# A change to a kernel

A Trainium2 kernel in raw Bass. Each change is traced through the code before it is run; then its result is given, and at the end why.

## The inputs

From the reference program:

~~~python
kernel_name = 'mk_prb_d1_jaxref_r4_0bb327'
_drawn_inputs = setup_inputs
def setup_inputs(seed: int=0):
    np.random.seed(seed)
    _w = jnp.asarray
    def _L0_attn_setup():
        import jax, jax.numpy as jnp
        import numpy as np
        H = 16
        SEG = 512
        DIL = 8
        BLOCK_M = 64
        key = jax.random.key(seed)
        k1, k2, k3 = jax.random.split(key, 3)
        B, M, D = (2, 2048, 256)
        x = jax.random.normal(k1, (B, M, D), dtype=jnp.float32)
        Wqkv = jax.random.normal(k2, (3 * D, D), dtype=jnp.float32) * 0.02
        Wout = jax.random.normal(k3, (D, D), dtype=jnp.float32) * 0.02
        return {'x': x, 'Wqkv': Wqkv, 'Wout': Wout}
    _L0_attn_in = _L0_attn_setup()
    def _L0_ffn_setup():
        import jax, jax.numpy as jnp
        import numpy as np
        HIDDEN = 256
        INTER = 1024
        key = jax.random.key(seed)
        k1, k2, k3, k4, k5 = jax.random.split(key, 5)
        hidden_states = jax.random.normal(k1, (4, 512, HIDDEN), dtype=jnp.float32)
        W1 = jax.random.normal(k2, (HIDDEN, INTER), dtype=jnp.float32) * (1.0 / np.sqrt(HIDDEN))
        b1 = jax.random.normal(k3, (INTER,), dtype=jnp.float32) * 0.02
        W2 = jax.random.normal(k4, (INTER, HIDDEN), dtype=jnp.float32) * (1.0 / np.sqrt(INTER))
        b2 = jax.random.normal(k5, (HIDDEN,), dtype=jnp.float32) * 0.02
        return {'hidden_states': hidden_states, 'W1': W1, 'b1': b1, 'W2': W2, 'b2': b2}
    _L0_ffn_in = _L0_ffn_setup()
    _d = {'L0_attn_x': _L0_attn_in['x'], 'L0_attn_Wqkv': _L0_attn_in['Wqkv'], 'L0_attn_Wout': _L0_attn_in['Wout'], 'L0_ffn_W1': _L0_ffn_in['W1'], 'L0_ffn_b1': _L0_ffn_in['b1'], 'L0_ffn_W2': _L0_ffn_in['W2'], 'L0_ffn_b2': _L0_ffn_in['b2']}
    _x0 = _d['L0_attn_x']
    _d['L0_attn_x'] = jax.random.normal(jax.random.fold_in(jax.random.key(seed), 1), (16, 1024, 256), dtype=_x0.dtype)
    del _x0
    return _d
def setup_inputs(seed=0):
    import zlib
    import numpy as np
    out = dict(_drawn_inputs(seed))
    spreads = {}
    factors = {'L0_attn_Wqkv': 5.357, 'L0_attn_Wout': 5.332, 'L0_ffn_b1': 4.93, 'L0_ffn_b2': 3.541}
    for name, (base, spread) in spreads.items():
        noise = np.random.default_rng([zlib.crc32(name.encode()), seed]).standard_normal(out[name].shape)
        drawn = base * np.exp(spread * noise) if base else spread * noise
        out[name] = jnp.asarray(drawn.astype(out[name].dtype))
    for name, factor in factors.items():
        out[name] = (out[name] * factor).astype(out[name].dtype)
    return out
~~~

## The kernel

This version passes the check below. Parts that the changes do not touch are left out, as marked.

~~~python
from contextlib import ExitStack
import concourse.bass as bass
from concourse import mybir
F32 = mybir.dt.float32
F32R = mybir.dt.float32r
ALU = mybir.AluOpType
ACT = mybir.ActivationFunctionType
AX = mybir.AxisListType
P = 128
H = 16
HD = 16
SEG = 512
DIL = 8
BLOCK_M = 64
KEYS = SEG // DIL
T = SEG // P
NB = SEG // BLOCK_M
PB = P // NB
PAIRS = H // 2
PW = 2 * HD
PR = 3 * PW
QUADS = 2
D = H * HD
DH = D // P
EPS = 1e-5
GUARD = 1e-10
def ln_attention_ffn(nc, x, wq_t, wkv_t, wout_t, w1, b1, w2, b2, out):
    NSEG = x.shape[0] * x.shape[1] // SEG
    INTER = w1.shape[1]
    NH = INTER // P
    SCALE = float(HD) ** -0.5
    HBUF = 4
# ... lines 33 to 40 stand in the diff
    x_key_rows = x.rearrange("b (k i) d -> (b k) i d", i=DIL)[:, 0]
    out_rows = out.rearrange("b (s p t) d -> (b s) p t d", p=P, t=T)
    with ExitStack() as ctx:
        def sb(name, shape, dt):
            return ctx.enter_context(nc.sbuf_tensor(name, shape, dt))
        def sem(name):
            return ctx.enter_context(nc.semaphore(name))
        identity = sb("identity", [P, P], F32)
        k_mask_t = sb("k_mask_t", [P, P], F32)
        k_mask = sb("k_mask", [P, P], F32)
        minus_half = sb("minus_half", [P, T + 1], F32)
        eps = sb("eps", [P, T + 1], F32)
        b1_cols = sb("b1_cols", [P, NH], F32)
        b2_rows = sb("b2_rows", [P, D], F32)
        wq = [sb(f"wq_{n}", [P, DH, D], F32R) for n in ("hi", "lo")]
        wkv = [sb(f"wkv_{n}", [P, DH, 2 * D], F32R) for n in ("hi", "lo")]
        wout = [sb(f"wout_{n}", [P, DH, D], F32R) for n in ("hi", "lo")]
        w1s = [sb(f"w1_{n}", [P, DH, INTER], F32R) for n in ("hi", "lo")]
        w2s = [sb(f"w2_{n}", [P, NH, D], F32R) for n in ("hi", "lo")]
        x_raw = sb("x_raw", [P, 2, T, D], F32)
        x_keys = sb("x_keys", [P, D], F32)
        x_b2 = sb("x_b2", [P, 2, T, D], F32)
        stats = sb("stats", [P, T + 1, 6], F32)
        mean_var = sb("mean_var", [P, T + 1, 2], F32)
        var_eps = sb("var_eps", [P, T + 1], F32)
        rstd = sb("rstd", [P, T + 1], F32)
        xn = sb("xn", [P, T, D], F32)
        xn_keys = sb("xn_keys", [P, D], F32)
# ... lines 69 to 80 stand in the diff
        den = sb("den", [P, QUADS * D * SEG // (HD * QUADS * P)], F32)
        rden = sb("rden", [P, QUADS * D * SEG // (HD * QUADS * P)], F32)
        rden_rows = sb("rden_rows", [P, QUADS, SEG], F32)
        den_dram = nc.dram_tensor("den_dram", [P // PW, 2, QUADS, SEG], F32).ap()
        rden_dram = nc.dram_tensor("rden_dram", [P // PW, 2, QUADS, SEG], F32).ap()
        att = sb("att", [P, QUADS, SEG], F32)
        att_part = [sb(f"att_{n}", [P, 2, QUADS, SEG], F32R) for n in ("hi", "lo")]
        h_full = sb("h_full", [P, HBUF, SEG], F32)
        h_part = [sb(f"h_{n}", [P, HBUF, SEG], F32R) for n in ("hi", "lo")]
        y = sb("y", [P, 2, T, D], F32)
        w1_raw = w_exp[:].rearrange("p a b -> p (a b)")[:, 0:DH * INTER].rearrange("p (c n) -> p c n", c=DH)
        w2_raw = w_exp[:].rearrange("p a b -> p (a b)")[:, DH * INTER:].rearrange("p (c n) -> p c n", c=NH)
        wkv_raw = y[:].rearrange("p a b c -> p (a b c)")[:, 0:2 * DH * D].rearrange("p (c n) -> p c n", c=DH)
        wq_raw = y[:].rearrange("p a b c -> p (a b c)")[:, 2 * DH * D:3 * DH * D].rearrange("p (c n) -> p c n", c=DH)
# ... lines 95 to 107 stand in the diff
        w2_loaded = sem("w2_loaded")
        identity_zero = sem("identity_zero")
        consts_made = sem("consts_made")
        masks_zero = sem("masks_zero")
        masks_made = sem("masks_made")
        k_mask_psum = sem("k_mask_psum")
        w_hi = sem("w_hi")
        w_lo = sem("w_lo")
        x_loaded = [sem(f"x_loaded{i}") for i in range(2)]
        x_keys_loaded = sem("x_keys_loaded")
        x_b2_ready = sem("x_b2_ready")
        stats_part = sem("stats_part")
        stats_ready = sem("stats_ready")
        var_ready = sem("var_ready")
        rstd_ready = sem("rstd_ready")
        xn_ready = sem("xn_ready")
        xn_keys_ready = sem("xn_keys_ready")
        xkey_psum = sem("xkey_psum")
        xkey_hi = sem("xkey_hi")
        xkey_lo = sem("xkey_lo")
        kv_psum = sem("kv_psum")
        kv_ready = sem("kv_ready")
        kt_psum = sem("kt_psum")
        k_ready = sem("k_ready")
        xt_psum = sem("xt_psum")
        xt_hi = sem("xt_hi")
        xt_lo = sem("xt_lo")
# ... lines 135 to 141 stand in the diff
        s_psum = sem("s_psum")
        max_ready = sem("max_ready")
        s_shifted = sem("s_shifted")
        w_ready = sem("w_ready")
        pv_psum = sem("pv_psum")
        num_den_ready = sem("num_den_ready")
        den_out = sem("den_out")
        den_in = sem("den_in")
        den_guarded = sem("den_guarded")
        num_merged = sem("num_merged")
        rden_out = sem("rden_out")
        rden_rows_in = sem("rden_rows_in")
        rden_ready = sem("rden_ready")
        att_ready = sem("att_ready")
# ... lines 156 to 165 left out
        def past(count):
            return max(count, 0) if isinstance(count, int) else count
        def iterations(eng, first_step, step):
# ... lines 169 to 173 left out
            with eng.Fori(1, NSEG // 2 - 2) as half:
                step(half * 2, 0, True, True, True, True)
                step(half * 2 + 1, 1, True, True, True, True)
            for s in range(NSEG - 4, NSEG):
                fixed(s)
        def tiles(par):
            return T + 1 - par
        def tile_steps(s, ffn):
            if isinstance(s, int) and s == -1:
                return {i: i for i in range(LAG, EARLY)}, {i: i - LAG for i in range(LAG, EARLY)}
            if isinstance(s, int) and s == 0:
                return {LAG + 2 + i: EARLY + LAG + i for i in range(NH - EARLY - LAG)}, \
                       {LAG + 2 + i: EARLY - LAG + i for i in range(NH - EARLY)}
            if not ffn:
                return {}, {}
            return {i: i for i in range(LAG, NH)}, {i: i - LAG for i in range(LAG, NH)}
        def tail_tiles(s, attention):
            if isinstance(s, int) and s < 0:
                return 0, [(0, 1), (EARLY, EARLY + 1)][s + 2]
            return s + 1, (0, 1) if attention else ()
        splits = [(wkv_raw, wkv, wqkv_loaded, 32), (wq_raw, wq, wqkv_loaded, 32), (w1_raw, w1s, w1_loaded, 16),
                  (w2_raw, w2s, w2_loaded, 80), (wout_raw, wout, w2_loaded, 80)]
        def f32(tile):
            return tile.bitcast(F32)
        block = ctx.enter_context(nc.Block())
        @block.sync
        def _(sp):
            def load_x(seg, par):
                sp.dma_start(x_raw[:, par], x_rows[seg]).then_inc(x_loaded[par], 16)
            def load_keys(seg):
                sp.dma_start(x_keys[:], x_key_rows[bass.ds(seg * KEYS, P)]).then_inc(x_keys_loaded, 16)
            def first_step():
                load_keys(0)
                load_x(0, 0)
                sp.dma_start(wq_raw, wq_t.rearrange("(c p) n -> p c n", p=P)).then_inc(wqkv_loaded, 16)
                sp.dma_start(wkv_raw, wkv_t.rearrange("(c p) n -> p c n", p=P)).then_inc(wqkv_loaded, 16)
                sp.dma_start(w1_raw, w1.rearrange("(c p) n -> p c n", p=P)).then_inc(w1_loaded, 16)
                sp.dma_start(w2_raw, w2.rearrange("(c p) n -> p c n", p=P)).then_inc(w2_loaded, 16)
                wout_heads = wout_t.rearrange("(c j a d) n -> c a j d n", c=DH, a=2, d=HD)
                for c in range(DH):
                    for a in range(2):
                        sp.dma_start(wout_raw[a::2, c], wout_heads[c, a]).then_inc(w2_loaded, 16)
# ... lines 216 to 236 stand in the diff
                    sp.dma_start(den_dram[:, a], num_den[1 - a::PW, :, a]).then_inc(den_out, 16)
            def den_spread(s):
                sp.wait_ge(den_out, (s + 1) * 32)
                sp.dma_start(den[:], den_dram.rearrange("j a q (c n) -> (j a q c) n", c=P // H)).then_inc(den_in, 16)
                sp.dma_start(num_den[1::2, :, 0], num_den[1::2, :, 1]).then_inc(num_merged, 16)
            def rden_to_dram(s):
                sp.wait_ge(rden_ready, s + 1)
                sp.dma_start(rden_dram.rearrange("j a q (c n) -> (j a q c) n", c=P // H), rden[:]).then_inc(rden_out, 16)
            def rden_spread(s):
                sp.wait_ge(rden_out, (s + 1) * 16)
                for j in range(P // PW):
                    sp.dma_start(rden_rows[PW * j:PW * (j + 1)].rearrange("p q n -> p (q n)"),
                                 rden_dram[j].rearrange("a q n -> a (q n)").unsqueeze(0).to_broadcast([HD, 2, QUADS * SEG])
                                 ).then_inc(rden_rows_in, 16)
            def step(s, par, ffn, attention, norm, load):
                if ffn:
                    rden_to_dram(s)
                if load:
                    sp.wait_ge(x_b2_ready, s + 2)
                    sp.wait_ge(xn_ready, s + 2)
                    load_x(s + 3, 1 - par)
                if load and par == 1:
                    sp.wait_ge(xn_keys_ready, s + 3)
# ... lines 260 to 276 stand in the diff
            iterations(sp, first_step, step)
            for par in range(2):
                sp.wait_ge(y_stored[par], 16 * (NSEG // 2))
        @block.gpsimd
        def _(pool):
            pool.memset(minus_half[:], -0.5).then_inc(consts_made, 1)
            pool.memset(eps[:], EPS).then_inc(consts_made, 1)
            pool.memset(identity[:], 0.0).then_inc(identity_zero, 1)
            pool.wait_ge(identity_zero, 1)
            pool.affine_select(out=identity[:], in_=identity[:], compare_op=ALU.not_equal, fill=1.0,
                               base=0, pattern=[[-1, P]], channel_multiplier=1).then_inc(consts_made, 1)
            def inverse_deviation(s, par):
                pool.wait_ge(stats_ready, s + 1)
                pool.wait_ge(xn_ready, past(s))
# ... lines 291 to 296 left out
            def hidden_lo(s, i):
                n = s * NH + i
                pool.wait_ge(h_ready, n + 1)
                pool.wait_ge(h_hi, n + 1)
                pool.wait_ge(h_used, past(n - HBUF + 1))
                pool.tensor_tensor(h_part[1][:, i % HBUF], h_full[:, i % HBUF], f32(h_part[0][:, i % HBUF]),
                                   ALU.subtract).then_inc(h_lo, 1)
            def attention_out(s, quad):
                pool.wait_ge(rden_rows_in, (s + 1) * 64)
                pool.wait_ge(num_merged, (s + 1) * 16)
                pool.wait_ge(att_hi, past((s - 1) * QUADS + quad + 1))
                pool.tensor_tensor(att[:, quad], num_den[:, quad, 0], rden_rows[:, quad], ALU.mult).then_inc(att_ready, 1)
            def attention_lo(s, quad, par):
                pool.wait_ge(att_ready, s * QUADS + quad + 1)
                pool.wait_ge(att_hi, s * QUADS + quad + 1)
                pool.tensor_tensor(att_part[1][:, par, quad], att[:, quad], f32(att_part[0][:, par, quad]),
                                   ALU.subtract).then_inc(att_lo, 1)
            def residual(s, par):
                if isinstance(s, int) and s == -1:
                    pool.wait_ge(const_loaded, 32)
                pool.wait_ge(x_loaded[1 - par], (s + par) * 8 + 16)
                pool.wait_ge(y_ready, past(s * YB))
                pool.tensor_tensor(x_b2[:, 1 - par], x_raw[:, 1 - par],
                                   b2_rows[:].unsqueeze(1).to_broadcast([P, T, D]), ALU.add).then_inc(x_b2_ready, 1)
            def step(s, par, ffn, attention, norm, load):
                first, _ = tile_steps(s, ffn)
                for i in range(LAG, NH):
                    if i in first:
                        hidden_lo(past(s), first[i])
                    if i == 2 and attention:
                        residual(s, par)
                if ffn:
                    for quad in range(QUADS):
                        attention_out(s, quad)
                    for quad in range(QUADS):
                        attention_lo(s, quad, par)
                segment, tail = tail_tiles(s, attention)
# ... lines 334 to 337 left out
            def first_step():
                inverse_deviation(0, 0)
                for i in range(LAG):
# ... lines 341 to 344 left out
        def _(act):
            def split_hi(n):
                raw, parts, loaded, count = splits[n]
                act.wait_ge(loaded, count)
                act.copy(parts[0][:], raw).then_inc(w_hi, 1)
            def hidden(s, i):
                n = s * NH + i
                if isinstance(n, int) and n == 0:
                    act.wait_ge(const_loaded, 32)
                act.wait_ge(h_psum, n + 1)
                act.wait_ge(h_lo, past(n - HBUF + 1))
                act.wait_ge(h_used, past(n - HBUF + 1))
                act.activation(h_part[0][:, i % HBUF], h_bank[i % 2][:], ACT.Relu,
                               bias=b1_cols[:, i:i + 1]).then_inc(h_hi, 1)
# ... lines 359 to 367 stand in the diff
                act.copy(att_part[0][:, par, quad], att[:, quad]).then_inc(att_hi, 1)
            def attention_drain(s, quad):
# ... lines 370 to 386 stand in the diff
            def pair_keys_hi(s, par):
                act.wait_ge(k_ready, s + 3)
                act.copy(k_part[0][:], k_full[:, par]).then_inc(k_hi, 1)
            def first_step():
                for n in range(2):
                    split_hi(n)
                keys_hi(-2)
                transposed_hi(-2, 0)
                split_hi(2)
                queries_hi(-2, 0)
                pair_keys_hi(-2, 0)
                queries_hi(-2, 1)
                for n in range(3, len(splits)):
                    split_hi(n)
                for i in range(LAG):
                    hidden(0, i)
# ... lines 403 to 414 stand in the diff
                    hidden(s, NH - 1)
                if attention:
                    exponential(s, PAIRS - 3)
                if attention:
                    exponential(s, PAIRS - 2)
                if norm:
                    pair_keys_hi(s, par)
                if attention:
                    exponential(s, PAIRS - 1)
                if norm:
                    for m in range(DH):
                        queries_hi(s, m)
                if ffn:
                    for quad in range(QUADS):
                        attention_hi(s, quad, par)
                if attention:
                    attention_drain(s, 0)
                segment, tail = tail_tiles(s, attention)
                for i in tail:
                    hidden(segment, i)
                if attention:
                    attention_drain(s, 1)
            iterations(act, first_step, step)
        @block.vector
        def _(dve):
            def split_lo(n):
                raw, parts, loaded, count = splits[n]
                dve.wait_ge(loaded, count)
                dve.wait_ge(w_hi, n + 1)
                dve.tensor_tensor(parts[1][:], raw, f32(parts[0][:]), ALU.subtract).then_inc(w_lo, 1)
            dve.memset(k_mask_t[:], 0.0).then_inc(masks_zero, 1)
            dve.memset(v[:].rearrange("p s n d -> p (s n d)"), 1.0).then_inc(masks_zero, 1)
            dve.wait_ge(masks_zero, 2)
            for b in range(2):
                rows = slice(b * KEYS, (b + 1) * KEYS)
# ... lines 450 to 456 stand in the diff
                    op = dve.bn_stats(stats[:, t], x_raw[:, par, t])
                if par == 0:
                    dve.wait_ge(x_keys_loaded, s * 8 + 16)
                    op = dve.bn_stats(stats[:, T], x_keys[:])
                op.then_inc(stats_part, 1)
            def mean_variance(s, par):
                for t in range(tiles(par)):
                    op = dve.bn_aggr(mean_var[:, t], stats[:, t])
                op.then_inc(stats_ready, 1)
            def statistics_done(s):
                dve.wait_ge(stats_part, s + 1)
                dve.wait_ge(var_ready, past(s))
            def normalise_keys(s):
                dve.wait_ge(stats_ready, s + 1)
                dve.wait_ge(rstd_ready, s + 1)
                dve.wait_ge(xkey_psum, past(s))
                dve.tensor_scalar(xn_keys[:], x_keys[:], mean_var[:, T, 0:1], rstd[:, T:T + 1],
# ... lines 474 to 488 stand in the diff
                                      k_mask[:].rearrange("p (a k) -> p a k", a=2).unsqueeze(1).to_broadcast(
                                          [P, DH, 2, KEYS]), ALU.mult).then_inc(k_ready, 1)
            def normalise(s, par):
                dve.wait_ge(stats_ready, s + 1)
                dve.wait_ge(rstd_ready, s + 1)
                dve.wait_ge(xt_psum, past(s * DH))
                for t in range(T):
                    op = dve.tensor_scalar(xn[:, t], x_raw[:, par, t], mean_var[:, t, 0:1], rstd[:, t:t + 1],
# ... lines 497 to 512 stand in the diff
                dve.tensor_scalar(den[:], den[:], GUARD, None, ALU.add).then_inc(den_guarded, 1)
                dve.wait_ge(den_guarded, s + 1)
                dve.wait_ge(rden_out, past(s * 16))
                dve.reciprocal(rden[:], den[:]).then_inc(rden_ready, 1)
# ... lines 517 to 523 stand in the diff
                dve.tensor_tensor(k_part[1][:], k_full[:, par], f32(k_part[0][:]), ALU.subtract).then_inc(k_lo, 1)
                for m in range(DH):
                    dve.wait_ge(q_hi, (s + 2) * DH + m + 1)
                    dve.tensor_tensor(q_part[1][:, m], h_bank[m][:], f32(q_part[0][:, m]),
                                      ALU.subtract).then_inc(q_lo, 1)
            def pair_values(s, par):
                dve.wait_ge(kv_ready, s + 3)
                dve.wait_ge(pv_psum, past((s + 1) * QUADS))
                for a in range(2):
                    dve.tensor_copy(
                        v[a * KEYS:(a + 1) * KEYS, par].rearrange("p n (d a) -> p n d a", a=2)[:, :, :, a],
                        kv[par * KEYS:(par + 1) * KEYS, D:].rearrange("p (n a d) -> p n a d", a=2, d=HD)[:, :, a, :]
# ... lines 536 to 558 stand in the diff
                    statistics(s + 3, 1 - par)
                    statistics_done(s + 3)
                if norm:
                    pair_values(s, par)
                if load:
                    mean_variance(s + 3, 1 - par)
                if ffn:
                    dve.wait_ge(x_b2_ready, s + 1)
                    dve.wait_ge(y_stored[par], past((s - par) * 8))
                    for b in range(YB):
                        dve.wait_ge(y_psum, s * YB + b + 1)
                        dve.tensor_tensor(y[:, par, 2 * b:2 * b + 2],
                                          y_bank[b][:].rearrange("p (t d) -> p t d", t=2),
                                          x_b2[:, par, 2 * b:2 * b + 2], ALU.add).then_inc(y_ready, 1)
            def first_step():
# ... lines 574 to 576 left out
                normalise_keys(0)
                normalise(0, 0)
                split_lo(0)
                split_lo(1)
                keys_lo(-2)
                transposed_lo(-2, 0)
                drain_kv(-2)
                split_lo(2)
                mask_k(-2)
# ... lines 586 to 594 left out
        def _(pe):
            def three_products(ps, pairs, start, stop, alone=True):
                for c, (stationary, moving) in enumerate(pairs):
                    for n, (a, b) in enumerate(((0, 0), (0, 1), (1, 0))):
                        mm = pe.matmul(ps, stationary[a], moving[b], start=start and c == 0 and n == 0,
                                       stop=stop and c == len(pairs) - 1 and n == 2, skip_group_check=not alone)
                return mm
            def first_product_waits(s, i, attention=True):
                n = s * NH + i
                if isinstance(n, int) and n == 0:
                    pe.wait_ge(w_lo, 3)
                if isinstance(n, int) and n < 2:
                    pe.wait_ge(q_lo, i + 1)
                elif isinstance(n, int) and n in (EARLY, EARLY + 1):
                    pe.wait_ge(q_lo, 2 * DH)
                elif i < 2 and attention:
                    pe.wait_ge(q_lo, (s + 1) * DH + i + 1)
                elif i >= 2:
                    pe.wait_ge(h_ready, n - 1)
            def first_product_chunk(i, par, c):
                return three_products(h_bank[i % 2][:],
                                      [([w[:, c, i * P:(i + 1) * P] for w in w1s], [x_[:, par, c] for x_ in xt])],
                                      c == 0, c == DH - 1)
            def first_product(s, i, par, attention=True):
                first_product_waits(s, i, attention)
                for c in range(DH):
                    mm = first_product_chunk(i, par, c)
                mm.then_inc(h_psum, 1)
            def second_product(s, i, tokens=range(T)):
                n = s * NH + i
                if isinstance(s, int) and s == 0 and i == 0:
# ... lines 626 to 629 left out
                for t in tokens:
                    if i == 0 and t % 2 == 0:
                        pe.wait_ge(y_ready, past((s - 1) * YB + t // 2 + 1))
                    mm = three_products(y_bank[t // 2][:, (t % 2) * D:(t % 2 + 1) * D],
                                        [([h[:, i % HBUF, t * P:(t + 1) * P] for h in h_part],
                                          [w[:, i, :] for w in w2s])], i == 0 and t % 2 == 0, False, alone=False)
                if T - 1 in tokens:
                    mm.then_inc(h_used, 1)
            def output_product(s, par):
                pe.wait_ge(att_hi, (s + 1) * QUADS)
                pe.wait_ge(att_lo, (s + 1) * QUADS)
                for t in range(T):
                    mm = three_products(y_bank[t // 2][:, (t % 2) * D:(t % 2 + 1) * D],
                                        [([a[:, par, m, t * P:(t + 1) * P] for a in att_part],
                                          [w[:, m, :] for w in wout]) for m in range(DH)],
# ... lines 645 to 685 stand in the diff
                    pe.wait_ge(w_lo, 2)
                pe.wait_ge(xt_hi, (s + 3) * DH)
                pe.wait_ge(xt_lo, (s + 3) * DH)
                if isinstance(s, int) and s == -1:
                    pe.wait_ge(h_ready, EARLY)
                else:
                    pe.wait_ge(h_ready, past(s * NH + NH - 1 + m))
# ... lines 693 to 744 stand in the diff
                    weighted_values(s, 0, par)
                segment, tail = tail_tiles(s, attention)
                if tail:
                    first_product(segment, tail[0], 1 - par if attention else par, norm)
# ... lines 749 to 755 stand in the diff
                    weighted_values(s, 1, par)
                if ffn:
# ... lines 758 to 764 stand in the diff
                keys_values(-2)
                queries(-2, 0, 0)
                transpose_k(-2)
                queries(-2, 0, 1)
                for i in range(LAG):
                    first_product(0, i, 0)
            iterations(pe, first_step, step)
def kernel(L0_attn_x, L0_attn_Wqkv, L0_attn_Wout, L0_ffn_W1, L0_ffn_b1, L0_ffn_W2, L0_ffn_b2):
    import numpy as np
    import concourse.bacc as bacc
    from concourse.bass_utils import run_bass_kernel_spmd
    wqkv = np.asarray(L0_attn_Wqkv)
    arrays = {
        "x": np.asarray(L0_attn_x),
        "wq_t": wqkv[:D].T,
        "wkv_t": wqkv[D:].T,
        "wout_t": np.asarray(L0_attn_Wout).T,
        "w1": np.asarray(L0_ffn_W1),
        "b1": np.asarray(L0_ffn_b1).reshape(-1, P).T,
# ... lines 784 to 794 left out
~~~

## The check

Each version is built for the chip and then run in the instruction-level simulator with its race detector on. The run must end, and the outputs must be finite and agree with the reference within bounds. A version can fail by a data race, a semaphore race, a deadlock, NaN or inf, wrong values, a read of memory that it has not written, or a refusal by the build. The simulator fills memory that was never written with NaN and refuses most reads of bytes that still belong to an earlier tile.

## Change 1, to the kernel above

~~~diff
--- before.py
+++ after.py
@@ -33,8 +33,7 @@
     LAG = 2
     EARLY = 5
     YB = 2
-    PAIR_ORDER = [half * (PAIRS // 2) + j for j in range(PAIRS // 2) for half in range(DH)]
-    PACKED = 16 * 6
+    GROUP = PAIRS // DH
     assert D == 256 and x.shape[2] == D and NSEG % 2 == 0 and NH == PAIRS and 2 * KEYS == P
     assert T == 4 and PB * NB == P
     x_rows = x.rearrange("b (s p t) d -> (b s) p t d", p=P, t=T)
@@ -69,12 +68,10 @@
         xt = [sb(f"xt_{n}", [P, 2, DH, SEG], F32R) for n in ("hi", "lo")]
         xkey = [sb(f"xkey_{n}", [P, DH, P], F32R) for n in ("hi", "lo")]
         q_part = [sb(f"q_{n}", [P, DH, SEG], F32R) for n in ("hi", "lo")]
-        q_pack = sb("q_pack", [P, PAIRS, SEG], F32R)
         kv = sb("kv", [P, 2 * D], F32)
         v = sb("v", [P, 2, PAIRS, PW], F32)
         k_full = sb("k_full", [P, 2, DH, P], F32)
         k_part = [sb(f"k_{n}", [P, DH, P], F32R) for n in ("hi", "lo")]
-        k_pack = sb("k_pack", [P, PAIRS, P], F32R)
         s_max = sb("s_max", [P, PAIRS, NB], F32)
         w_exp = sb("w_exp", [P, PAIRS, SEG], F32)
         num_den = sb("num_den", [P, QUADS, 2, SEG], F32)
@@ -95,13 +92,13 @@
         wout_raw = y[:].rearrange("p a b c -> p (a b c)")[:, 3 * DH * D:].rearrange("p (c n) -> p c n", c=DH)
         def bank(name):
             return ctx.enter_context(nc.psum_tensor(name, [P, SEG], F32))
-        misc_banks = ctx.enter_context(nc.psum_tensor("misc", [P, 2, SEG], F32))
-        misc = [misc_banks[:, i] for i in range(2)]
         h_bank = [bank(f"h_bank{i}") for i in range(2)]
-        s_bank = [bank(f"s_bank{i}") for i in range(2)]
+        s_banks = ctx.enter_context(nc.psum_tensor("s_banks", [P, GROUP, SEG], F32))
+        s_bank = [s_banks[:, i] for i in range(GROUP)]
+        xt_bank = s_bank[0:2]
+        pv_bank = [s_banks[:, 2:4], s_banks[:, 0:2]]
+        key_bank = (s_bank[3], s_bank[2])
         y_bank = [bank(f"y_bank{i}") for i in range(YB)]
-        def key_banks(s):
-            return (s_bank[0], s_bank[1]) if isinstance(s, int) and s == -2 else (misc[1], misc[0])
         const_loaded = sem("const_loaded")
         wqkv_loaded = sem("wqkv_loaded")
         w1_loaded = sem("w1_loaded")
@@ -135,7 +132,6 @@
         q_psum = sem("q_psum")
         q_hi = sem("q_hi")
         q_lo = sem("q_lo")
-        pair_packed = [sem(f"pair_packed{j}") for j in range(PAIRS // 2)]
         v_ready = sem("v_ready")
         k_hi = sem("k_hi")
         k_lo = sem("k_lo")
@@ -216,21 +212,6 @@
                 sp.dma_start(b1_cols[:], b1).then_inc(const_loaded, 16)
                 sp.dma_start(b2_rows[:], b2.partition_broadcast(P)).then_inc(const_loaded, 16)
                 load_x(1, 1)
-                for j in range(PAIRS // 2):
-                    pack(-2, j)
-            def pack(s, j):
-                if j == 0:
-                    sp.wait_ge(k_hi, s + 3)
-                    sp.wait_ge(k_lo, s + 3)
-                for r, part in enumerate((0, 0, 1)):
-                    sp.dma_start(f32(k_pack[PW * r:PW * (r + 1), j::PAIRS // 2, :]),
-                                 f32(k_part[part][PW * j:PW * (j + 1)])).then_inc(pair_packed[j], 16)
-                if j == 0:
-                    sp.wait_ge(q_hi, (s + 3) * DH)
-                    sp.wait_ge(q_lo, (s + 3) * DH)
-                for r, part in enumerate((0, 1, 0)):
-                    sp.dma_start(f32(q_pack[PW * r:PW * (r + 1), j::PAIRS // 2, :]),
-                                 f32(q_part[part][PW * j:PW * (j + 1)])).then_inc(pair_packed[j], 16)
             def den_to_dram(s):
                 sp.wait_ge(num_den_ready, (s + 1) * QUADS)
                 for a in range(2):
@@ -260,17 +241,9 @@
                     load_keys(s + 3)
                 if ffn:
                     rden_spread(s)
-                if norm:
-                    pack(s, 0)
-                    pack(s, 1)
                 if attention:
                     den_to_dram(s + 1)
-                if norm:
-                    pack(s, 2)
-                if attention:
                     den_spread(s + 1)
-                if norm:
-                    pack(s, 3)
                 if ffn:
                     sp.wait_ge(y_ready, (s + 1) * YB)
                     sp.dma_start(out_rows[s], y[:, par]).then_inc(y_stored[par], 16)
@@ -359,9 +332,8 @@
                 act.activation(h_full[:, i % HBUF], h_bank[i % 2][:], ACT.Relu,
                                bias=b1_cols[:, i:i + 1]).then_inc(h_ready, 1)
             def exponential(s, n):
-                pair = PAIR_ORDER[n]
                 act.wait_ge(s_shifted, (s + 1) * PAIRS + n + 1)
-                act.activation(w_exp[:, pair], w_exp[:, pair], ACT.Exp).then_inc(w_ready, 1)
+                act.activation(w_exp[:, n], w_exp[:, n], ACT.Exp).then_inc(w_ready, 1)
             def attention_hi(s, quad, par):
                 act.wait_ge(att_ready, s * QUADS + quad + 1)
                 act.wait_ge(y_psum, past((s - 1) * YB))
@@ -370,17 +342,17 @@
                 n = (s + 1) * QUADS + quad + 1
                 act.wait_ge(pv_psum, n)
                 act.wait_ge(att_ready, past(n - QUADS))
-                act.copy(num_den[:, quad], misc_banks[:]).then_inc(num_den_ready, 1)
+                act.copy(num_den[:, quad], pv_bank[quad]).then_inc(num_den_ready, 1)
             def keys_hi(s):
                 act.wait_ge(xkey_psum, s + 4)
                 act.wait_ge(kv_psum, past(s + 2))
                 act.copy(xkey[0][:].rearrange("p c k -> p (c k)"),
-                         key_banks(s)[0][:, 0:DH * P]).then_inc(xkey_hi, 2)
+                         key_bank[0][:, 0:DH * P]).then_inc(xkey_hi, 2)
             def transposed_hi(s, par):
                 act.wait_ge(h_psum, past((s + 1) * NH))
                 for c in range(DH):
                     act.wait_ge(xt_psum, (s + 2) * DH + c + 1)
-                    act.copy(xt[0][:, par, c], misc[c][:]).then_inc(xt_hi, 1)
+                    act.copy(xt[0][:, par, c], xt_bank[c]).then_inc(xt_hi, 1)
             def queries_hi(s, m):
                 act.wait_ge(q_psum, (s + 2) * DH + m + 1)
                 act.copy(q_part[0][:, m], h_bank[m][:]).then_inc(q_hi, 1)
@@ -403,12 +375,12 @@
             def step(s, par, ffn, attention, norm, load):
                 first, _ = tile_steps(s, ffn)
                 for i in range(LAG, NH - 1):
-                    if i == 3 and norm and par == 0:
-                        keys_hi(s)
                     if attention:
                         exponential(s, i - LAG)
                     if i in first:
                         hidden(past(s), first[i])
+                if norm and par == 0:
+                    keys_hi(s)
                 if norm:
                     transposed_hi(s, par)
                 if NH - 1 in first:
@@ -450,7 +422,7 @@
                 dve.memset(k_mask_t[rows].rearrange("p (a b d) -> p a b d", b=2, d=HD)[:, :, b, :],
                            SCALE).then_inc(masks_made, 1)
             dve.wait_ge(k_mask_psum, 1)
-            dve.tensor_copy(k_mask[:], s_bank[1][:, 0:P]).then_inc(masks_made, 1)
+            dve.tensor_copy(k_mask[:], s_bank[2][:, 0:P]).then_inc(masks_made, 1)
             def statistics(s, par):
                 dve.wait_ge(x_loaded[par], (s - par) * 8 + 16)
                 for t in range(T):
@@ -474,15 +446,15 @@
                                   ALU.subtract, ALU.mult).then_inc(xn_keys_ready, 2)
             def keys_lo(s):
                 dve.wait_ge(xkey_hi, s + 4)
-                dve.tensor_tensor(xkey[1][:].rearrange("p c k -> p (c k)"), key_banks(s)[0][:, 0:DH * P],
+                dve.tensor_tensor(xkey[1][:].rearrange("p c k -> p (c k)"), key_bank[0][:, 0:DH * P],
                                   f32(xkey[0][:]).rearrange("p c k -> p (c k)"),
                                   ALU.subtract).then_inc(xkey_lo, 2)
             def drain_kv(s):
                 dve.wait_ge(kv_psum, s + 4)
-                dve.tensor_copy(kv[:], key_banks(s)[1][:]).then_inc(kv_ready, 2)
+                dve.tensor_copy(kv[:], key_bank[1][:]).then_inc(kv_ready, 2)
             def mask_k(s):
                 dve.wait_ge(kt_psum, s + 4)
-                kt = key_banks(s)[0][:, 0:DH * P].rearrange("p (c s k) -> p c s k", c=DH, s=2)
+                kt = key_bank[0][:, 0:DH * P].rearrange("p (c s k) -> p c s k", c=DH, s=2)
                 for seg in range(2):
                     dve.tensor_tensor(k_full[:, seg].rearrange("p c (a k) -> p c a k", a=2),
                                       kt[:, :, seg].unsqueeze(2).to_broadcast([P, DH, 2, KEYS]),
@@ -497,16 +469,15 @@
                                            ALU.subtract, ALU.mult)
                 op.then_inc(xn_ready, 1)
             def shift_scores(s, n):
-                pair = PAIR_ORDER[n]
-                ps = s_bank[n % 2][:].rearrange("p (t n i) -> p t n i", t=T, n=NB)
+                ps = s_bank[n % GROUP].rearrange("p (t n i) -> p t n i", t=T, n=NB)
                 dve.wait_ge(s_psum, (s + 1) * PAIRS + n + 1)
-                dve.tensor_reduce(s_max[:, pair], ps.rearrange("p t n i -> p n t i"), AX.XY,
+                dve.tensor_reduce(s_max[:, n], ps.rearrange("p t n i -> p n t i"), AX.XY,
                                   ALU.max).then_inc(max_ready, 1)
                 if n == 0:
                     dve.wait_ge(pv_psum, past((s + 1) * QUADS))
                 dve.wait_ge(max_ready, (s + 1) * PAIRS + n + 1)
-                top = s_max[:, pair].unsqueeze(1).unsqueeze(3).to_broadcast([P, T, NB, PB])
-                dve.tensor_tensor(w_exp[:, pair].rearrange("p (t n i) -> p t n i", t=T, n=NB), ps, top,
+                top = s_max[:, n].unsqueeze(1).unsqueeze(3).to_broadcast([P, T, NB, PB])
+                dve.tensor_tensor(w_exp[:, n].rearrange("p (t n i) -> p t n i", t=T, n=NB), ps, top,
                                   ALU.subtract).then_inc(s_shifted, 1)
             def invert_den(s):
                 dve.wait_ge(den_in, (s + 1) * 16)
@@ -517,7 +488,7 @@
             def transposed_lo(s, par):
                 for c in range(DH):
                     dve.wait_ge(xt_hi, (s + 2) * DH + c + 1)
-                    dve.tensor_tensor(xt[1][:, par, c], misc[c][:], f32(xt[0][:, par, c]),
+                    dve.tensor_tensor(xt[1][:, par, c], xt_bank[c], f32(xt[0][:, par, c]),
                                       ALU.subtract).then_inc(xt_lo, 1)
             def finish_projections(s, par):
                 dve.wait_ge(k_hi, s + 3)
@@ -536,23 +507,25 @@
                     ).then_inc(v_ready, 1)
             def step(s, par, ffn, attention, norm, load):
                 keys = norm and par == 0
-                for n in range(PAIRS):
-                    if n == 0 and keys:
-                        normalise_keys(s + 2)
-                    if n == 4 and keys:
-                        drain_kv(s)
-                    if n == 5 and keys:
-                        mask_k(s)
-                    if n == 6 and norm:
-                        transposed_lo(s, par)
+                for n in range(GROUP):
                     if attention:
                         shift_scores(s, n)
-                    if n == 1 and norm:
-                        normalise(s + 2, par)
-                    if n == 1 and keys:
-                        keys_lo(s)
-                    if n == 4 and ffn:
-                        invert_den(s)
+                if keys:
+                    normalise_keys(s + 2)
+                if norm:
+                    normalise(s + 2, par)
+                if ffn:
+                    invert_den(s)
+                for n in range(GROUP, PAIRS):
+                    if attention:
+                        shift_scores(s, n)
+                if keys:
+                    keys_lo(s)
+                if norm:
+                    transposed_lo(s, par)
+                if keys:
+                    drain_kv(s)
+                    mask_k(s)
                 if norm:
                     finish_projections(s, par)
                 if load:
@@ -645,41 +618,47 @@
                                         False, t % 2 == 1, alone=False)
                     if t % 2 == 1:
                         mm.then_inc(y_psum, 1)
-            def scores(s, n):
-                pair = PAIR_ORDER[n]
-                if n % 2 == 0:
-                    pe.wait_ge(pair_packed[n // 2], (s + 2) * PACKED)
-                pe.wait_ge(s_shifted, past((s + 1) * PAIRS + n - 1))
-                pe.matmul(s_bank[n % 2][:], k_pack[0:PR, pair], q_pack[0:PR, pair], start=True,
-                          stop=True).then_inc(s_psum, 1)
+            def scores(s, half, par):
+                pe.wait_ge(k_ready, s + 2 + par)
+                pe.wait_ge(k_hi, s + 2)
+                pe.wait_ge(k_lo, s + 2)
+                pe.wait_ge(q_hi, (s + 1) * DH + half + 1)
+                pe.wait_ge(q_lo, (s + 1) * DH + half + 1)
+                if half == 0:
+                    pe.wait_ge(num_den_ready, past((s + 1) * QUADS))
+                else:
+                    pe.wait_ge(s_shifted, (s + 1) * PAIRS + GROUP)
+                for n, (a, b) in enumerate(((0, 0), (0, 1), (1, 0))):
+                    for j in range(GROUP):
+                        rows = slice(PW * j, PW * (j + 1))
+                        mm = pe.matmul(s_bank[j], k_part[a][rows, half], q_part[b][rows, half],
+                                       start=n == 0, stop=n == 2)
+                        if n == 2:
+                            mm.then_inc(s_psum, 1)
             def transpose_x(s, par):
                 pe.wait_ge(xn_ready, s + 3)
-                pe.wait_ge(num_den_ready, past((s + 1) * QUADS))
-                if par == 0 and not (isinstance(s, int) and s == -2):
-                    pe.wait_ge(kv_ready, s + 4)
-                    pe.wait_ge(k_ready, s + 4)
+                pe.wait_ge(s_shifted, past((s + 1) * PAIRS + GROUP + 2))
                 for c in range(DH):
                     for t in range(T):
-                        mm = pe.transpose(misc[c][:, t * P:(t + 1) * P], xn[:, t, c * P:(c + 1) * P], identity[:])
+                        mm = pe.transpose(xt_bank[c][:, t * P:(t + 1) * P], xn[:, t, c * P:(c + 1) * P], identity[:])
                     mm.then_inc(xt_psum, 1)
             def transpose_keys(s):
                 pe.wait_ge(xn_keys_ready, s + 4)
-                pe.wait_ge(num_den_ready, past((s + 1) * QUADS))
+                pe.wait_ge(s_shifted, past((s + 2) * PAIRS))
                 for c in range(DH):
-                    mm = pe.transpose(key_banks(s)[0][:, c * P:(c + 1) * P], xn_keys[:, c * P:(c + 1) * P], identity[:])
+                    mm = pe.transpose(key_bank[0][:, c * P:(c + 1) * P], xn_keys[:, c * P:(c + 1) * P], identity[:])
                 mm.then_inc(xkey_psum, 2)
             def keys_values(s):
                 if isinstance(s, int) and s == -2:
                     pe.wait_ge(w_lo, 1)
                 pe.wait_ge(xkey_hi, s + 4)
                 pe.wait_ge(xkey_lo, s + 4)
-                pe.wait_ge(num_den_ready, past((s + 1) * QUADS))
-                three_products(key_banks(s)[1][:], [([k[:, c] for k in xkey], [w[:, c] for w in wkv]) for c in range(DH)],
+                three_products(key_bank[1][:], [([k[:, c] for k in xkey], [w[:, c] for w in wkv]) for c in range(DH)],
                                True, True).then_inc(kv_psum, 2)
             def transpose_k(s):
                 pe.wait_ge(kv_ready, s + 4)
                 for m in range(DH):
-                    mm = pe.transpose(key_banks(s)[0][:, m * P:(m + 1) * P], kv[:, m * P:(m + 1) * P], identity[:])
+                    mm = pe.transpose(key_bank[0][:, m * P:(m + 1) * P], kv[:, m * P:(m + 1) * P], identity[:])
                 mm.then_inc(kt_psum, 2)
             def queries(s, par, m):
                 if isinstance(s, int) and s == -2:
@@ -693,52 +672,49 @@
                 three_products(h_bank[m][:], [([w[:, c, m * P:(m + 1) * P] for w in wq],
                                                [x_[:, par, c] for x_ in xt]) for c in range(DH)],
                                True, True).then_inc(q_psum, 1)
-            def weighted_values_waits(s, quad, norm):
+            def weighted_values_waits(s, quad, par, norm):
                 pe.wait_ge(v_ready, (s + 2) * 2)
-                pe.wait_ge(w_ready, (s + 1) * PAIRS + PAIRS - (QUADS - 1 - quad))
-                if quad == 0 and norm:
+                pe.wait_ge(w_ready, (s + 1) * PAIRS + (quad + 1) * GROUP)
+                if quad == 0 and norm and par == 0:
+                    pe.wait_ge(k_ready, s + 4)
+                if quad == 1 and norm:
                     pe.wait_ge(xt_lo, (s + 3) * DH)
-                else:
-                    pe.wait_ge(num_den_ready, (s + 1) * QUADS + quad)
             def weighted_values(s, quad, par):
                 for j in range(PAIRS // QUADS):
                     pair = quad * (PAIRS // QUADS) + j
                     for a in range(2):
                         rows = slice(a * KEYS, (a + 1) * KEYS)
-                        mm = pe.matmul(misc[a][PW * j:PW * (j + 1)], v[rows, 1 - par, pair], w_exp[rows, pair],
+                        mm = pe.matmul(pv_bank[quad][PW * j:PW * (j + 1), a], v[rows, 1 - par, pair], w_exp[rows, pair],
                                        start=True, stop=True)
                 mm.then_inc(pv_psum, 1)
             def step(s, par, ffn, attention, norm, load):
                 first, second = tile_steps(s, ffn)
                 if attention:
-                    scores(s, 0)
-                    scores(s, 1)
+                    scores(s, 0, par)
                 for i in range(LAG, NH):
-                    if i == 3 and norm and par == 0:
+                    if i == 5 and attention:
+                        scores(s, 1, par)
+                    if i == NH - 1 and norm and par == 0:
                         transpose_keys(s)
-                    if i == 5 and norm and par == 0:
-                        keys_values(s)
-                    if i == 6 and norm and par == 0:
-                        transpose_k(s)
                     if i == NH - 1 and norm:
                         transpose_x(s, par)
                     if i in first:
                         first_product(past(s), first[i], par if ffn else 1 - par)
-                    if attention and i > LAG:
-                        scores(s, i - 1)
                     if i in second:
                         second_product(past(s), second[i])
+                if norm and par == 0:
+                    keys_values(s)
                 if ffn:
                     second_product(s, NH - 2)
-                if attention:
-                    scores(s, NH - 1)
+                if norm and par == 0:
+                    transpose_k(s)
                 if norm:
                     for m in range(DH):
                         queries(s, par, m)
                 if ffn:
                     second_product(s, NH - 1, range(T - 1))
                 if attention:
-                    weighted_values_waits(s, 0, norm)
+                    weighted_values_waits(s, 0, par, norm)
                 if ffn:
                     second_product(s, NH - 1, range(T - 1, T))
                 if attention:
@@ -749,7 +725,7 @@
                     first_product_waits(segment, tail[1], norm)
                     first_product_chunk(tail[1], 1 - par if attention else par, 0)
                 if attention:
-                    weighted_values_waits(s, 1, norm)
+                    weighted_values_waits(s, 1, par, norm)
                 if tail:
                     first_product_chunk(tail[1], 1 - par if attention else par, 1).then_inc(h_psum, 1)
                 if attention:
@@ -758,7 +734,7 @@
                     output_product(s, par)
             pe.wait_ge(consts_made, 3)
             pe.wait_ge(masks_made, 2)
-            pe.transpose(s_bank[1][:, 0:P], k_mask_t[:], identity[:]).then_inc(k_mask_psum, 1)
+            pe.transpose(s_bank[2][:, 0:P], k_mask_t[:], identity[:]).then_inc(k_mask_psum, 1)
             def first_step():
                 transpose_keys(-2)
                 transpose_x(-2, 0)
~~~

### Trace

1. Hunks in order.
- Constants: `PAIR_ORDER` and `PACKED` go; `GROUP = PAIRS // DH` = 4.
- SBUF: `q_pack` and `k_pack` go.
- PSUM: `misc` and the two `s_bank` tensors become `s_banks` [P,4,SEG]. `xt_bank` = banks 0,1; `pv_bank` = banks 2,3 for quad 0 and 0,1 for quad 1; `key_bank` = (3,2).
- `pair_packed`, `pack` and SP's pack calls go.
- ACT: `exponential` uses `n` directly; drains read `pv_bank`; `keys_hi` moves after the tile loop.
- DVE: `k_mask` is read from bank 2; four scores, then normalisations and `invert_den`, four scores, then key and transpose drains.
- PE: `scores` per half on 32-row slices; changed waits in `transpose_x`, `transpose_keys`, `keys_values` and `weighted_values_waits`; new step order.

2. Space and operands. PSUM is 2 `h_bank` + 4 `s_banks` + 2 `y_bank` = 8 banks of 2 KiB, the same total as before; SBUF shrinks. `k_part[a][rows, half]` is [32,128] and `q_part[b][rows, half]` is [32,512], both starting at partition 32j, j = 0..3. The Trainium skill's tensor engine page allows row tiles at 0/32/64/96. Each j writes its own bank, so two row tiles never share one. Each bank's three products run with start at n=0 and stop at n=2, so interleaving across banks clears no other group's bits. `weighted_values` sends its two row tiles (0 and 64) to separate banks through index `a`. These forms close.

3. Start-up. The mask transpose writes bank 2, and DVE copies it before `xkey_lo`. `keys_values(-2)` waits `xkey_lo` before overwriting bank 2. `transpose_k(-2)` rewrites bank 3 after `kv_ready` 2, later than `keys_lo`; `keys_hi` is covered by `xkey_hi`. At s=-1, `scores` waits `k_ready` 2, `k_hi` 1, `k_lo` 1, `q_hi` 1, `q_lo` 1. DVE gives `q_lo` after its xt and key reads, and ACT gives `q_hi` after its own. The four banks are free.

4. Counts in a middle trip, s=1, par=1. `scores(1,0)` waits `k_ready` 4 (two pairs of masks), `k_hi` 3, `q_hi` 5 and `num_den_ready` 4 (drains of steps -1 and 0). Half 1 waits `s_shifted` 2*8+4 = 20, so banks 0..3 have been read for pairs 0..3. Each count matches its producer.

5. Without packing, are `k_part` and `q_part` overwritten while PE reads them? `pair_keys_hi` follows `exponential(s, 6)`, which needs `s_shifted` of pair 6 and hence `s_psum` of half 1, j=2, pass n=2. Passes 0 and 1, PE's only readers of `k_part[0]`, are over, because matmuls complete in order. DVE writes `k_part[1]` after `shift_scores(s, 7)`. `q_part[0]` is written after `q_psum`, issued behind both halves; `q_part[1]` follows `q_hi`. Closed.

6. Could the moved key work deadlock, at s=2, par=0? DVE shifts 0..3, normalises, inverts the earlier segment's den, then shifts 4..7; PE's half 1 at i=5 needs only the first four. At i=7, `transpose_keys` needs all eight shifts, which depend on nothing later on PE. ACT reaches `keys_hi` after `hidden(2,6)`, whose product is at PE i=6. `transposed_hi` waits `h_psum` 24, met by product 7 behind the transposes. `keys_lo`, `transposed_lo` and `drain_kv` follow; PE's `transpose_k` waits `kv_ready` 6, then `mask_k` releases `pair_keys_hi`. No cycle appears. SP loses only pack commands, so den traffic comes sooner.

7. Bank reuse in steps with norm. `transpose_x` takes banks 0,1 after `s_shifted` base+6, so pairs 4 and 5 are read. `transpose_keys` and `keys_values` take 3 and 2 after base+8. For quad 0 at par=1, the printed `w_ready` wait covers pairs 0..3 only, although pairs 6 and 7 sit in banks 2,3. There `queries` has already waited `xt_lo` (s+3)*DH, and `transposed_lo` follows all eight shifts on DVE. At par=0, `k_ready` s+4 also follows them. Quad 1 takes 0,1 after `w_ready` for all eight and `xt_lo`. All these close when norm is true.

8. The last attention step. NSEG = 16*1024/512 = 32. `for s in range(NSEG - 4, NSEG)` runs s=28..31. The flag-setting lines are left out, but attention at s handles segment s+1 and norm segment s+2, so s=30 must have attention with no norm: segment 31 needs attention and segment 32 does not exist. Does PE at s=30 still wait for pairs 6 and 7 before quad 0?

9. PE waits at s=30. `scores(30,0)`: earlier drains. `scores(30,1)`: `s_shifted` 31*8+4 = 252. `transpose_x`, `transpose_keys`, `keys_values`, `transpose_k` and `queries` are all skipped. Quad 0 waits `v_ready` 64, supplied by `pair_values` through s=29, and `w_ready` 31*8+4 = 252, giving exponentials 0..3. Both conditional waits need norm. The old `num_den_ready` wait is gone, and the old `w_ready` count demanded all but one exponential.

10. Might the FFN order supply the edge indirectly? `second_product` waits are partly left out; its operands for tile 7 come from ACT `hidden(30,7)` and Pool `hidden_lo`. On ACT, `hidden(30,7)` precedes `exponential(30, 5)`, so it stands behind `exponential(30, 4)` only: `s_shifted` 253, pair 4. Pool reaches `hidden_lo` for tile 7 before `attention_out`, and its `residual` waits on x and earlier y. None reaches the shifts of pairs 6 and 7 (`s_shifted` 255 and 256).

11. The colliding accesses. DVE `shift_scores(30,6)` and `(30,7)` read `s_bank[2]` and `s_bank[3]` in `tensor_reduce` and then `tensor_tensor`. PE `weighted_values(30,0)` writes `pv_bank[0]` = `s_banks[:, 2:4]` with start=True, the same bytes. PE's FIFO puts it after scores half 1, but not after DVE's reads of those results. The PSUM page calls for a semaphore guard by bank and quadrant; here none exists. The later tail product and quad 1's full `w_ready` wait come too late.

12. Remaining places. Quad 1 at s=30 waits `w_ready` 256, so all shifts are over before banks 0,1 are written. `w_exp` reuse is guarded by `pv_psum` at n=0. `num_den` drains keep `att_ready`. s=31 has no attention.

13. Weighing. The build and the wait cycle look sound and the counts agree. The one fault is the missing order between quad 0's write to banks 2,3 and the last two score reads when norm is false, at s=30. FFN work may separate them in time, but no semaphore does. The forecast is a data race, with doubt left only by omitted waits.

Verdict before the run: it fails with a data race (chance of passing: 13 in 100).

### Result

The version failed with a data race.

~~~text
PsumBankConflict: PSUM bank conflict (core 0): PE WRITE(s_banks) and the earlier DVE READ(s_banks) both use PSUM bank 4, partitions 0-31, and nothing orders them: the earlier instruction is DVE instruction #1362 and engine PE is only synchronized with DVE instructions through #1358.
Prior Instruction I-2350 : DVE TensorTensor wait:S[max_ready]>=255 out=[dt.float32@w_exp_set+3072:[[4096, 128], [1, 512]]] in=[dt.float32@s_banks_set+1024:[[2048, 128], [1, 512]], dt.float32@s_max_set+48:[[64, 128], [0, 4], [1, 8], [0, 16]]] op=AluOpType.subtract  update:S[s_shifted]++1
Current Instruction I-4547 :  PE Matmult out=[dt.float32@s_banks_set+1024:[[2048, 32], [1, 512]]] in=[dt.float32@w_exp_set:[[4096, 64], [1, 512]], dt.float32@v_set+256:[[512, 64], [1, 32]]] start_tensor_calc=True stop_tensor_calc=True tile_size=(64, 32) tile_position=(0, 0) 
~~~

## Trying a fix

Step 11 found this fault. `max_ready` >= 255 is 31*8+6+1, so the DVE read is `shift_scores(30, 6)`; offset 1024 of `s_banks` is `s_bank[2]`, which PE's `weighted_values(30, 0)` overwrites. Before quad 0, PE must wait for all eight shifts, also without `norm`.

~~~diff
--- before.py
+++ after.py
@@ -676,4 +676,6 @@
                 pe.wait_ge(v_ready, (s + 2) * 2)
                 pe.wait_ge(w_ready, (s + 1) * PAIRS + (quad + 1) * GROUP)
+                if quad == 0:
+                    pe.wait_ge(s_shifted, (s + 2) * PAIRS)
                 if quad == 0 and norm and par == 0:
                     pe.wait_ge(k_ready, s + 4)
~~~

At s=30 the wait asks for `s_shifted` 256, which the shift of pair 7 supplies after its last read of bank 3; pair 6 is earlier on DVE. Both halves of `scores` already stand ahead on PE, and no shift needs quad 0 of the same step, so no cycle arises. With `norm` the order already held. Left-out lines and a fault hidden behind the first race are the remaining doubt, a small one. Chance of passing: 90 in 100.

The patched version passed the check.

The pass confirms that no race is left in the simulator with this wait; the patched version was not run on a chip. The patch cures the fault and keeps the change's bank sharing and unpacked scores. Steps with `norm` already had this order by the printed waits, so only s=30 gains an edge: quad 0 can no longer overlap the last two shifts, which read its banks. The printed lines show no second place to mend.

## Why change 1 failed

The deciding rule is the PSUM page's: different engines on one bank and quadrant need a semaphore between them. Before the change quad 0 wrote `misc[a]`, banks separate from `s_bank`, so its wait did not have to cover the score reads. By that page an overlap on a chip raises `PSUM_COLLISION` and corrupts data, so results on a chip can be wrong too (not run).

The trace in hindsight. The forecast before the run was right. Steps 8, 9 and 11 decided it, and they hold. The one indirect edge of step 10, to pair 4's shift, likely matches the message's #1358, at two DVE instructions per pair. Step 8 inferred the flags of s=30 from left-out lines, and step 10 noted `second_product` waits partly left out. The failing run settles both: PE writes quad 0 in that step, with no edge to pair 6. Pair 7's conflict is not in the message; the patched version's count of 256 covers it too.

To carry over. When a change lets two results share a PSUM bank, check that a wait, or a chain of waits and queue order, puts the last access by another engine before the new write on every flag setting, including a last step where optional work and its waits are skipped.
